# A change to a kernel

A Trainium2 kernel in raw Bass. Each change is traced through the code before it is run; then its result is given, and at the end why.

## The inputs

The reference program's inputs, by name, type and shape:

~~~text
L0_attn_x: float32 [16, 256, 128]
L0_attn_W_theta: float32 [32, 128]
L0_attn_W_phi: float32 [32, 128]
L0_attn_W_g: float32 [128, 128]
L0_ffn_w1_w: float32 [512, 128]
L0_ffn_w1_s: float32 [512]
L0_ffn_w2_w: float32 [512, 128]
L0_ffn_w2_s: float32 [512]
L0_ffn_h1_w: float32 [512, 512]
L0_ffn_h1_s: float32 [512]
L0_ffn_h2_w: float32 [512, 512]
L0_ffn_h2_s: float32 [512]
L0_ffn_w3_w: float32 [128, 512]
L0_ffn_w3_s: float32 [128]
L1_attn_W_Q: float32 [128, 128]
L1_attn_W_K: float32 [128, 128]
L1_attn_W_V: float32 [128, 128]
L1_attn_W_O: float32 [128, 128]
L1_ffn_Wr: float32 [8, 128]
L1_ffn_A: float32 [8, 64, 128]
L1_ffn_Bw: float32 [8, 128, 64]
~~~

## The kernel

This version passes the check below. Parts that the changes do not touch are left out, as marked.

~~~python
from contextlib import ExitStack
from dataclasses import dataclass, field
import numpy as np
import concourse.bass as bass
from concourse import mybir
F32 = mybir.dt.float32
F32R = mybir.dt.float32r
BF16 = mybir.dt.bfloat16
ALU = mybir.AluOpType
ACT = mybir.ActivationFunctionType
AX = mybir.AxisListType.X
NB = 16
S = 256
D = 128
HID = 512
NC = 8
TC = 512
NH = 16
DHEAD = 8
EPS = 1e-5
NEG = -1.0e30
SCALE = float(1.0 / np.sqrt(np.float32(DHEAD)))
PARTS = [(0, 1024), (1024, 2048), (2048, 3072), (3072, 4352), (4352, 5632)]
NEEDED = (1, 3, 5)
@dataclass
class Step:
    name: str
    n: int
    c: int = 0
    j: int = 0
    h: int = 0
    u: int = 0
    g: int = 0
    s: int = 0
    kind: str = ""
    b: int = 0
    b2: int = 0
    i: int = 0
    x: int = 0
    emptied: list = field(default_factory=list)
    emptied2: list = field(default_factory=list)
    given: object = None
    src: object = None
    at: dict = field(default_factory=dict)
    done: float = 0.0
TAKES = {
    "cast_v": [("V", 0.85, 0.95)], "cast_a": [("A", 1.1, 1.2)], "low": [("V", 1.3, 1.4)], "scan": [("A", 1.1, 1.2)],
    "second_parts": [("V", 0.4, 0.5)], "flag": [("P", 0.2, 0.3), ("V", 0.1, 0.15)], "mark": [("P", 0.1, 0.1)],
    "masks": [("G", 2.5, 2.5)],
    "stat": [("V", 1.19, 1.28)], "power": [("G", 1.34, 1.38)], "scaled": [("V", 0.07, 0.15)],
    "norm": [("V", 0.51, 0.6), ("G", 1.54, 1.57)], "norm_v": [("V", 0.75, 0.83)], "norm_a": [("A", 1.54, 1.65)],
    "xtf": [("P", 0.36, 0.6), ("A", 0.48, 0.59), ("V", 0.6, 0.69)], "xta": [("P", 0.36, 0.6), ("A", 0.48, 0.59)],
    "xtp": [("P", 0.36, 0.6), ("A", 0.48, 0.59)],
    "up_first": [("P", 2.7, 2.85)], "up": [("P", 0.92, 1.07)], "silu": [("A", 0.57, 0.68)], "mul": [("V", 0.66, 0.75)],
    "split": [("A", 0.49, 0.6), ("V", 0.6, 0.69)], "hid": [("P", 0.92, 1.07)], "gelu": [("A", 0.69, 0.66)],
    "down": [("P", 0.92, 1.07)], "y": [("A", 0.57, 0.67)], "back": [("P", 0.37, 0.6), ("V", 0.6, 0.68)],
    "fuse": [("P", 0.25, 0.35), ("A", 0.2, 0.3)], "gram": [("P", 0.99, 1.06), ("A", 0.26, 0.36)],
    "half": [("P", 0.5, 0.57), ("A", 0.26, 0.36)], "fold": [("P", 0.5, 0.57), ("A", 0.26, 0.36)],
    "att0": [("P", 1.08, 1.15), ("V", 0.6, 0.68)],
    "table": [("P", 1.1, 1.3), ("V", 0.6, 0.68)], "logit": [("P", 0.37, 0.55), ("V", 0.85, 0.95)],
    "tanh": [("A", 0.09, 0.2)], "gate": [("V", 0.14, 0.23)], "pick": [("G", 2.75, 2.82)], "pick_b": [("G", 1.25, 1.3)],
    "expert": [("P", 0.42, 0.6), ("V", 0.33, 0.41)],
    "qk": [("P", 0.95, 1.02), ("V", 1.9, 2.05)], "turned": [("G", 1.23, 1.27)],
    "cast0": [("A", 0.52, 0.62), ("S", 0.95, 0.95), ("D", 2.5)], "rest0": [("G", 1.11, 1.16)],
    "cast1": [("A", 0.52, 0.62), ("S", 0.95, 0.95), ("D", 2.5)],
    "rest1": [("G", 1.12, 1.16), ("S", 0.95, 0.95), ("D", 2.3)], "reloc": [("S", 2.95, 2.95), ("D", 5.0)],
    "value": [("P", 0.83, 1.05), ("A", 0.48, 0.59)], "vexp": [("A", 0.31, 0.41)], "ones": [("S", 2.4, 2.4), ("D", 6.0)],
    "pass1": [("P", 0.29, 0.46), ("V", 0.868, 0.95)], "peak": [("V", 0.14, 0.22), ("A", 0.13, 0.24), ("G", 0.2, 0.26)],
    "max_out": [("P", 0.22, 0.29), ("V", 0.2, 0.27), ("S", 1.18, 1.18), ("D", 3.8)],
    "pass2": [("P", 0.17, 0.34), ("A", 0.69, 0.81), ("G", 0.59, 0.63)],
    "weigh": [("P", 0.69, 0.78)], "weighed": [("P", 0.69, 0.78), ("A", 0.27, 0.38)],
    "upright": [("P", 0.45, 0.6), ("V", 0.65, 0.73)],
    "flat": [("P", 0.27, 0.44), ("A", 0.27, 0.38)], "proj": [("P", 0.64, 0.71), ("V", 0.33, 0.41)], "store": [("S", 0.9, 0.9)],
    "half_stat": [("V", 0.85, 1.0)], "half_power": [("G", 0.8, 0.8)], "half_norm": [("V", 0.5, 0.6)],
    "half_xt": [("P", 0.3, 0.44), ("A", 0.27, 0.38)], "half_expert": [("P", 0.45, 0.71), ("V", 0.33, 0.42)],
    "half_store": [("S", 0.9, 0.9)],
    "lone": [("P", 0.25, 0.4), ("A", 0.15, 0.2)], "lone_x": [("P", 0.4, 0.55), ("A", 0.15, 0.2)],
    "lone_m": [("P", 0.2, 0.35), ("V", 0.1, 0.16)], "lone_g": [("P", 0.5, 0.6), ("V", 1.0, 1.1)],
    "lone_power": [("G", 0.7, 0.7)], "lone_df": [("V", 0.07, 0.15)],
}
HOPS = {"P": 0.06, "V": 0.04, "A": 0.04, "G": 0.08, "S": 0.05}
COMES = {"stat": [3.5], "cast_v": [5.6, 12.6], "cast_a": [7.1, 8.5, 10.6]}
BESIDE = ("norm",)
TILES = {"pass1": "h", "pass2": "h", "weigh": "q", "weighed": "q", "max_out": "q"}
TABLES = {"silu": "silu", "gelu": "gelu", "pass2": "exp"}
AHEAD = 0.0
STAY = 0.0
WEIGH = 5.9
KEPT = 5
SLOTS = 8
QUEUED = 1.0
LEAD = 20
LONE = 4.0
FILLED = 0.65
QUEUE = [(0, 0), (0, 1), (0, 2), (0, 3), (0, 4), (1, 0), (0, 5), (0, 6), (0, 7),
         (1, 1), (1, 2), (1, 3), (1, 4), (1, 5), (1, 6), (1, 7)]
class Ring:
    def __init__(self, ids):
        self.ids, self.i = list(ids), -1
        self.free = {k: [] for k in self.ids}
    def get(self, order):
        while True:
            for k in range(len(self.ids)):
                i = self.ids[(self.i + 1 + k) % len(self.ids)]
                free = self.free[i]
                if free is not None and order.left(free) <= order.clock["P"] + AHEAD:
                    self.i = self.ids.index(i)
                    self.free[i] = None
                    return i, free
            yield
class Banks:
    def __init__(self, free):
        self.free, self.ids = free, [6, 7]
    def get(self, order):
        while True:
            for i in self.ids:
                free = self.free[i]
                if free is not None and order.left(free) <= order.clock["P"] + AHEAD:
                    self.free[i] = None
                    return i, free
            yield
class Order:
    def __init__(self):
        self.steps, self.count = [], {}
        self.clock = dict.fromkeys("PVAGS", 0.0)
        self.lnr = Ring(range(3))
        self.xtr = Ring(range(2))
        self.bank = [[] for _ in range(8)]
        self.sr = Banks(self.bank)
        self.gr = Ring(range(3))
        self.l0r = Ring(range(1))
        self.moer = Ring(range(2))
        self.xpr = Ring(range(2))
        self.rope = Ring(range(1))
        self.yr = Ring(range(1))
        self.jobs = []
        self.l0_done = set()
        self.queue = list(QUEUE)
        self.ups = 0
        self.opened = False
        self.last_down = {}
        self.dead = []
        self.first = None
        self.turn = {"prep": 0, "reloc": 0, "peaks": 0, "probs": 0, "weigh": 0}
        self.qfree = [None] * KEPT
        self.vfree = [None] * KEPT
        self.otfree = [[], []]
        self.vqfree = [[], []]
        self.vcfree = [[], []]
        self.hmfree = []
        self.pbfree = [[] for _ in range(SLOTS)]
        self.outs = [0] * NC
        self.added, self.picked = set(), {}
        self.into = [0, 0]
# ... lines 155 to 158 left out
    def put(self, name, **k):
        n = self.count.get(name, 0)
        self.count[name] = n + 1
        if name in ("up", "hid", "down"):
            self.into[k["s"]] += 1
            self.lasts = k["s"]
        elif name == "xtf":
            self.into[k["s"]] = 0
        st = Step(name, n, **k)
        self.steps.append(st)
        src = list(st.src) if isinstance(st.src, (list, tuple)) else [st.src]
        if name in ("hid", "down"):
            src = src[st.x:st.x + 2]
        ready = max([s.at["A"] if s.name in ("cast0", "cast1") else s.done for s in src if s is not None]
                    + [self.left(st.emptied)])
        later = self.left(st.emptied2)
        if n < len(COMES.get(name, ())):
            ready = max(ready, COMES[name][n])
        t = ready
        late = name + "_late" if self.dead and name + "_late" in TAKES else name
        if name == "up" and not self.opened:
            late = "up_first"
        for i, (eng, us, *way) in enumerate(TAKES[late]):
            if eng == "D":
                t += us
                continue
            if eng == "P":
                kind = TILES.get(name, "f")
                self.clock["P"] += 0.094 * (kind != self.pe)
                self.pe = kind
            if eng == "A":
                table = "gelu" if name == "tanh" and self.table == "silu" else TABLES.get(name, self.table)
                self.clock["A"] += 1.29 * (table != self.table)
                self.table = table
            if i or name == "up":
                t = max(t, later - 0.45 * (name == "up"))
            s0 = max((ready if name in BESIDE else t) + HOPS[eng], self.clock[eng])
            if eng == "P":
                self.fill(s0)
                self.idle_from = s0 + us
            self.note(eng, s0, s0 + us, name)
            self.clock[eng] = s0 + us
            t = st.at[eng] = s0 + way[0]
        st.done = max([t] + [st.at[e] for e in st.at if name in BESIDE])
        return st
    def fill(self, t):
        free = {b: f for b, f in enumerate(self.bank) if f}
        if not free or not self.opened:
            return
        each = 0.06 if self.count.get("masks") else 0.23
        b = min(free, key=lambda b: self.left(free[b]))
        n = int((t - max(self.idle_from, self.left(free[b]) + 0.06) - 0.15) * FILLED / each)
        if n > 1:
            self.note("P", max(self.idle_from, self.left(free[b]) + 0.06), max(self.idle_from, self.left(free[b]) + 0.06) + each * n, "keep")
            k = self.count.get("keep", 0)
            self.count["keep"] = k + 1
            self.steps.insert(-1, Step("keep", k, x=n, b=b, kind="w" if each > 0.1 else "", emptied=free[b]))
    def note(self, eng, a, z, name):
        pass
    def left(self, steps):
        return max([s.at["A"] if s.name == "pass2" else s.at["V"] - 0.25 if s.name == "logit" else s.done
                    for s in steps or []] + [0.0])
    def add(self, prio, job, tiles="f"):
        self.jobs.append((prio, len(self.steps), job, tiles))
    def run(self):
        while self.jobs:
            n = len(self.steps)
            self.jobs.sort(key=lambda j: ((j[0]() if callable(j[0]) else j[0]) - STAY * (j[3] == self.pe), j[1]))
            for j in list(self.jobs):
                if next(j[2], "end") == "end":
                    self.jobs.remove(j)
                if len(self.steps) > n:
                    break
            else:
                self.clock["P"] += 0.1
                assert self.clock["P"] < 1e4, "no job can go on"
    def until(self, t):
        while self.clock["P"] + AHEAD < t:
            yield
    def single(self):
        while True:
            ok = [b for b in range(6) if self.bank[b] is not None and self.left(self.bank[b]) <= self.clock["P"] + AHEAD]
            if ok:
                b = min(ok, key=lambda b: self.left(self.bank[b]))
                free, self.bank[b] = self.bank[b], None
                return b, free
            yield
    def pair(self, eng):
        while True:
            for b in (4, 2, 0):
                if self.clock[eng] < self.clock["P"] + QUEUED and self.bank[b] is not None and self.bank[b + 1] is not None and self.left(self.bank[b] + self.bank[b + 1]) <= self.clock["P"] + AHEAD:
                    return b
            yield
    def layer_norm(self, kind, c, src):
        i, free = yield from self.lnr.get(self)
        st = self.put("stat", kind=kind, c=c, i=i, emptied=free, src=src)
        yield from self.until(st.done - 0.5)
        st = self.put("power", kind=kind, c=c, i=i, src=st)
        yield from self.until(st.done - 0.3)
        if kind == "n":
            st = self.put("scaled", c=c, i=i, src=st)
        nm = self.put("norm_a" if kind == "n" else "norm", kind=kind, c=c, i=i, src=st)
        yield from self.until(nm.done)
        return i, nm
# ... lines 263 to 285 left out
    def feed(self, s, box):
        p, c = box["ffn"]
        while not self.opened:
            yield
        while p and c not in self.l0_done:
            yield
        i, nm = yield from self.layer_norm("f", c, None)
        b, free = yield from self.sr.get(self)
        xt = self.put("xtf", c=c, s=s, i=i, b=b, emptied=free, src=nm)
        self.lnr.free[i] = [xt]
        self.sr.free[b] = [xt]
        box["xt"] = xt
    def next_feed(self, s):
        if not self.queue:
            return None
        box = {"ffn": self.queue.pop(0)}
        self.add(1, self.begin(box) if box["ffn"] == QUEUE[0] else self.feed(s, box))
        return box
    def rank(self, s):
        return 3 - 0.01 * self.into[s]
    def stream(self, s):
        box = self.next_feed(s)
        while box:
            p, c = box["ffn"]
            first = (p, c) == QUEUE[0]
            while "xt" not in box:
                yield
            xt = box["xt"]
# ... lines 314 to 328 left out
            for j in range(4):
# ... lines 330 to 338 left out
                self.bank[b], self.bank[b2] = [si], [h]
                if last is not None:
                    parts.append(self.put("split", c=c, j=j - 1, s=s, g=0, i=last.i, src=last))
                    self.gr.free[last.i] = [parts[-1]]
# ... lines 343 to 375 left out
            self.add(2.85, self.ending(p, c, b, mm))
        if self.first is None:
            self.first = s
        self.dead.append(mm)
    def ending(self, p, c, b, mm):
        _, free = yield from self.yr.get(self)
        y = self.put("y", c=c, b=b, src=mm, emptied=free)
        self.bank[b] = [y]
        yield from self.until(y.done)
        b, free = yield from self.sr.get(self)
        bk = self.put("back", c=c, b=b, emptied=free, src=y)
        self.sr.free[b] = [bk]
        self.yr.free[0] = [bk]
        self.add(2, self.first_moe(c, bk) if p else self.attn0(c, bk))
    def normed_T(self, kind, c, src):
        yield from self.until(src.done - 0.5)
        i, nm = yield from self.layer_norm(kind, c, src)
        x, xfree = yield from self.xtr.get(self)
        b, free = yield from self.sr.get(self)
        xt = self.put("xta", c=c, i=i, x=x, b=b, emptied=free, emptied2=xfree, src=nm)
        self.lnr.free[i] = [xt]
        self.sr.free[b] = [xt]
        yield from self.until(xt.done)
        return x, xt
# ... lines 400 to 426 left out
    def moe(self, c, src, kind):
# ... lines 428 to 435 left out
        gt = self.put("gate", c=c, i=n, src=gt)
        while kind == "n" and c >= NC - 3 and self.turn["probs"] < NB:
            yield
        wb = self.put("pick", c=c, i=n, src=gt, given=lg)
# ... lines 440 to 449 left out
    def first_moe(self, c, src):
        o = yield from self.moe(c, src, "m")
        yield from self.prepare(c, o)
    def prepare(self, c, src):
        sr = self.sr
        while self.turn["prep"] != c:
            yield
        yield from self.until(src.done - 0.5)
# ... lines 458 to 466 left out
        for side in (1, 0):
            if a is not None:
                yield from self.until(a.at["G"] - 1.0)
            b, free = yield from sr.get(self)
# ... lines 471 to 478 left out
                a = self.put(rest, c=c, g=side, src=a)
        self.rope.free[0] = []
        b, free = yield from sr.get(self)
        va = self.put("value", c=c, x=x, b=b, emptied=free)
        sr.free[b] = [va]
        self.xpr.free[x] = [va]
        for h in range(2):
            self.add(2.5, self.attend(2 * c + h, a, va))
        if c >= NC - 2:
            self.add(LONE, self.lone(c, x, xt))
    def lone(self, c, x, xt):
        while len(self.dead) < 2:
            yield
        sr, i, mm = self.sr, c - NC + 4, xt
        for name in ("lone", "lone_x", "lone_m", "lone_g"):
            yield from self.until(mm.done)
            b, free = yield from sr.get(self)
            mm = self.put(name, c=c, x=x, i=i, b=b, emptied=free, src=mm)
            sr.free[b] = [mm]
            if name == "lone_x":
                self.added.add(c)
        lg = mm
        for name in ("lone_power", "lone_df", "tanh", "gate"):
            yield from self.until(mm.done - 0.3)
            mm = self.put(name, c=c, i=i, src=mm)
        while self.turn["probs"] < 2 * c - 4:
            yield
        self.picked[c] = [self.put("pick", c=c, i=i, src=mm, given=lg), self.put("pick_b", c=c, i=i, src=mm)]
    def opening(self):
        for n in range(KEPT):
            m = 1 if n < 3 else 2
            while len(self.dead) < m:
                yield
            yield from self.until(self.dead[m - 1].done)
            if m == 2:
                self.sr.ids = [6, 7, 5, 4]
            self.qfree[n] = [self.dead[m - 1]]
            self.vfree[n] = [self.put("ones", i=n, x=m, src=self.dead[m - 1])]
    def attend(self, u, prep, va):
        while self.turn["reloc"] != u or self.qfree[u % KEPT] is None:
            yield
        yield from self.until(max(self.left(self.qfree[u % KEPT]), prep.done - 0.5))
        rl = self.put("reloc", u=u, c=u // 2, emptied=self.qfree[u % KEPT], src=prep)
        self.qfree[u % KEPT] = None
        self.turn["reloc"] += 1
        self.add(self.lead, self.peaks(u, rl), "h")
        while self.vfree[u % KEPT] is None:
            yield
        yield from self.until(self.left(self.vfree[u % KEPT]))
        self.put("vexp", u=u, src=va, emptied=self.vfree[u % KEPT])
        self.vfree[u % KEPT] = None
    def lead(self):
        return 5.5 if self.count.get("pass1", 0) < self.count.get("pass2", 0) + LEAD else 6.5
    def peaks(self, u, rl):
        while self.turn["peaks"] != u:
            yield
        yield from self.until(rl.done)
        for i in range(8):
            k = yield from self.pair("V")
            p1 = self.put("pass1", u=u, g=i, src=rl, b=k, emptied=self.bank[k] + self.bank[k + 1])
            self.bank[k] = self.bank[k + 1] = [p1]
            yield
        self.turn["peaks"] += 1
        self.add(5.2, self.maxima(u, p1))
    def maxima(self, u, p1):
        yield from self.until(p1.done - 0.3)
        pk = self.put("peak", u=u, src=p1, emptied=self.hmfree)
        yield from self.until(pk.done)
        b, free = yield from self.sr.get(self)
        mx = self.put("max_out", u=u, b=b, emptied=free, src=pk)
        self.hmfree = [mx]
        self.sr.free[b] = [mx]
        yield from self.until(mx.done)
        self.add(6, self.probs(u, mx), "h")
    def probs(self, u, mx):
        while self.turn["probs"] != u or len(self.dead) < 2:
            yield
        ps = []
        self.add(WEIGH, self.weigher(u, ps), "q")
        for i in range(8):
            while self.pbfree[i % SLOTS] is None:
                yield
            k = yield from self.pair("A")
            p2 = self.put("pass2", u=u, g=i, b=k, src=mx, emptied=self.bank[k] + self.bank[k + 1],
                          emptied2=self.pbfree[i % SLOTS])
            self.pbfree[i % SLOTS] = None
            self.bank[k] = self.bank[k + 1] = [p2]
            ps.append(p2)
            if i < 7:
                yield
        self.qfree[u % KEPT] = [p2]
        self.turn["probs"] += 1
        if u == NB - 1:
            self.sr.ids = [6, 7, 5, 4, 3, 2, 1, 0]
    def weigher(self, u, ps):
        while self.turn["weigh"] != u:
            yield
        for g in range(4):
            while len(ps) < 2 * g + 2:
                yield
            yield from self.until(ps[2 * g + 1].done)
            if g % 2 == 0:
                while self.otfree[u % 2] is None:
                    yield
                b, free = yield from self.sr.get(self)
                w = self.put("weigh", u=u, g=g, b=b, emptied=free)
            else:
                w = self.put("weighed", u=u, g=g, b=b, emptied2=self.otfree[u % 2], src=w)
                self.otfree[u % 2] = [] if g < 3 else None
                self.sr.free[b] = [w]
            self.pbfree[2 * g % SLOTS] = self.pbfree[(2 * g + 1) % SLOTS] = [w]
            if g < 3:
                yield
        self.turn["weigh"] += 1
        self.vfree[u % KEPT] = [w]
        self.add(6.6, self.fin(u, w))
    def fin(self, u, w):
        yield from self.until(w.done)
        while self.vqfree[u % 2] is None:
            yield
        vqfree, self.vqfree[u % 2] = self.vqfree[u % 2], None
        b, free = yield from self.sr.get(self)
        o = self.put("upright", u=u, b=b, emptied=free, emptied2=vqfree, src=w)
        self.sr.free[b] = [o]
        self.otfree[u % 2] = [o]
        while self.vcfree[u % 2] is None:
            yield
        yield from self.until(o.done)
        b, free = yield from self.sr.get(self)
        on = self.put("flat", u=u, b=b, emptied=free, emptied2=self.vcfree[u % 2], src=o)
        self.vqfree[u % 2] = self.sr.free[b] = [on]
        self.vcfree[u % 2] = None
        yield from self.until(on.done)
        while u // 2 >= NC - 2 and u // 2 not in self.added:
            yield
        b, free = yield from self.sr.get(self)
# ... lines 615 to 626 left out
    def half_moe(self, u, src):
# ... lines 628 to 640 left out
        yield from self.until(xt.done)
        while c not in self.picked:
            yield
        pk = self.picked[c][u % 2]
# ... lines 645 to 649 left out
    def lay(self):
        self.add(lambda: self.rank(0), self.stream(0))
        self.add(lambda: self.rank(1), self.stream(1))
        self.add(4, self.opening())
        self.run()
class Once:
    def __init__(self, e, seen=None):
        self.e, self.seen = e, dict(seen or {})
    def wait_ge(self, sem, n):
        if n > 0 and self.seen.get(id(sem), 0) < n:
            self.e.wait_ge(sem, n)
            self.seen[id(sem)] = n
def build(nc, I, out):
    order = Order()
    with ExitStack() as ctx:
        def sb(name, shape, dt=F32):
            return ctx.enter_context(nc.sbuf_tensor(name, shape, dt))
        def sem(name):
            return ctx.enter_context(nc.semaphore(name))
        X = sb("X", [128, 32, D])
        IDN = sb("IDN", [128, 128])
        IDB = sb("IDB", [128, 128], BF16)
        IM = sb("IM", [128, 2, 128], BF16)
        MK = sb("MK", [128, 2, 2, 128], BF16)
        SC = sb("SC", [128, 17])
        TH = sb("TH", [32, 2, 128])
        PG = sb("PG", [128, 128])
        WR = sb("WR", [128, 8])
        WQ = sb("WQ", [128, 3, 128])
        WO = sb("WO", [128, 128])
        COS = sb("COS", [128, S])
        SIN = sb("SIN", [128, S])
        MHALF = sb("MHALF", [128, 4])
        ST = sb("ST", [128, 3, 4, 6])
        MV = sb("MV", [128, 3, 4, 2])
        VE = sb("VE", [128, 3, 4])
        RS = sb("RS", [128, 3, 4])
        NR = sb("NR", [128, 3, 4])
        XN = sb("XN", [128, 3, 4, 128])
        XT = sb("XT", [128, 2, TC])
        TOP = sb("TOP", [128, 4, 2, 8])
        WHO = sb("WHO", [128, 4, 2, 8], mybir.dt.uint32)
        BOTH = sb("BOTH", [1, 4, 2, 2], mybir.dt.uint32)
        DF = sb("DF", [128, 4, 2])
        TT = sb("TT", [128, 4, 2])
        GS = sb("GS", [128, 4, 2, 2])
        PT = sb("PT", [128, 8, 128])
        WT = sb("WT", [128, 2, 128])
        WB = sb("WB", [128, 2, 2, 128])
        MEAN = sb("MEAN", [128, 1])
        LV, LX, LC, LE, LR = (sb(n, [128, 2, 2]) for n in ("LV", "LX", "LC", "LE", "LR"))
        FL = sb("FL", [128, 5])
        FS = sb("FS", [128, 6])
        FI = sb("FI", [1, 1], mybir.dt.int32)
        Y = sb("Y", [128, TC])
        AT = sb("AT", [128, 128])
        CG = sb("CG", [128, 2, 128])
        T1 = sb("T1", [128, 2, 128])
        T2 = sb("T2", [128, 2, 128])
        XP = sb("XP", [128, 2, TC])
        AE = XT[:, 0, :].rearrange("p (k d) -> p k d", k=4)
        BT = XT[:, 1, :].rearrange("p (k d) -> p k d", k=4)
        MASKS = XP[:, 0, :].rearrange("p (k d) -> p k d", k=4)
        RA = sb("RA", [128, 2, TC])
        MX = sb("MX", [128, 2, 4, NH])
        PK = sb("PK", [128, 2, 2, NH])
        HM = sb("HM", [128, 2, 2, NH], BF16)
        MT = sb("MT", [32, 2, S], BF16)
        def staged(stack, name, shape, dt=F32):
            return stack.enter_context(nc.sbuf_tensor(name, shape, dt))
        early = ExitStack()
        W5 = staged(early, "W5", [128, 5632])
        early.close()
        VS = sb("VS", [128, 32, 128])
        CB = sb("CB", [128, 2, 3, TC], BF16)
        first = ExitStack()
        XH, XL, PH_, PL_ = {}, {}, {}, {}
        for s in (order.first, 1 - order.first):
            XH[s] = staged(first, f"XH{s}", [128, TC], F32R)
            XL[s] = staged(first, f"XL{s}", [128, TC], F32R)
            for k in "ab":
                PH_[s, k] = staged(first, f"{k}h{s}", [128, 4 * TC], F32R)
                PL_[s, k] = staged(first, f"{k}l{s}", [128, 4 * TC], F32R)
        G = staged(first, "G", [128, 3, TC])
        WH = staged(first, "WH", [128, 5632], F32R)
        WL = staged(first, "WL", [128, 5632], F32R)
        first.close()
        QS, KS, VA = {}, {}, {}
        for n in range(KEPT):
            QS[n] = sb(f"QS{n}", [128, 8, S], BF16)
            KS[n] = sb(f"KS{n}", [128, 8, S], BF16)
            VA[n] = sb(f"VA{n}", [128, 2, NH, 32])
        PB = sb("PB", [128, SLOTS, 3, 2, 128])
        OT = [sb(f"OT{n}", [128, 2, S]) for n in range(2)]
        VC = sb("VC", [128, 2, S])
        VQ = sb("VQ", [128, 2, 2, 128])
        RC = sb("RC", [128, 2 * NH])
        WBL = sb("WBL", [128, 2, 2, 128])
        PSA = ctx.enter_context(nc.psum_tensor("PSA", [128, 8, 512], F32))
        DQ = nc.dram_tensor("dq", [NB, 6, 2, 8, 8, S], BF16)
        DKK = nc.dram_tensor("dk", [NB, 6, 2, 8, 8, S], BF16)
        s_w = [sem(f"s_w{i}") for i in range(5)]
        s_id, s_sc, s_rest = sem("s_id"), sem("s_sc"), sem("s_rest")
        s_x = [sem(f"s_x{i}") for i in range(NC)]
        s_dk = [[sem(f"s_dq{c}"), sem(f"s_dk{c}")] for c in range(2)]
        s_one = [sem(f"s_one{u}") for u in range(KEPT)]
        s_far = [sem(f"s_far{u}") for u in range(KEPT)]
        s_qs = [sem(f"s_qs{u}") for u in range(KEPT)]
        s_m = [sem(f"s_m{u}") for u in range(KEPT)]
        v_first = sem("v_first")
        a_hm, g_hm = sem("a_hm"), sem("g_hm")
        g_ve = sem("g_ve")
        s_out, p_up_right, p_flat, v_vq, a_vc = (sem(n) for n in ("s_out", "p_up_right", "p_flat", "v_vq", "a_vc"))
        p_xtf, p_up, p_hid, p_down, p_back = (sem(n) for n in ("p_xtf", "p_up", "p_hid", "p_down", "p_back"))
        p_xta, p_fuse, p_gram, p_half, p_fold, p_att0 = (
            sem(n) for n in ("p_xta", "p_fuse", "p_gram", "p_half", "p_fold", "p_att0"))
        p_logit, p_table, p_expert, p_xtp, p_qk = (sem(n) for n in ("p_logit", "p_table", "p_expert", "p_xtp", "p_qk"))
        p_value, p_max, p_pass1, p_pass2, p_weigh = (
            sem(n) for n in ("p_value", "p_max", "p_pass1", "p_pass2", "p_weigh"))
        p_proj, p_flag = sem("p_proj"), sem("p_flag")
        p_half_xt, p_half_expert, a_half_xt = (sem(n) for n in ("p_half_xt", "p_half_expert", "a_half_xt"))
        v_half_stat, v_half_ve, v_half_xn = (sem(n) for n in ("v_half_stat", "v_half_ve", "v_half_xn"))
        g_half_rs = sem("g_half_rs")
        p_lone, a_lone, p_lone_x, a_lone_x, p_lone_m, v_lone = (
            sem(n) for n in ("p_lone", "a_lone", "p_lone_x", "a_lone_x", "p_lone_m", "v_lone"))
        p_lone_g, v_lone_top, v_lone_who, v_lone_both, v_lone_df, g_lone, v_lone_scaled = (
            sem(n) for n in ("p_lone_g", "v_lone_top", "v_lone_who", "v_lone_both", "v_lone_df", "g_lone", "v_lone_scaled"))
        a_xh, a_silu, a_gelu, a_hi, a_y, a_wh = (sem(n) for n in ("a_xh", "a_silu", "a_gelu", "a_hi", "a_y", "a_wh"))
        a_xn, a_xt, a_fuse, a_gram, a_half, a_fold, a_tanh = (
            sem(n) for n in ("a_xn", "a_xt", "a_fuse", "a_gram", "a_half", "a_fold", "a_tanh"))
        a_xp, a_value, a_vexp, a_prob, a_ot, a_scan, a_cast = (
            sem(n) for n in ("a_xp", "a_value", "a_vexp", "a_prob", "a_ot", "a_scan", "a_cast"))
        v_stat, v_nr, v_xn, v_xl, v_h, v_lo, v_x = (
            sem(n) for n in ("v_stat", "v_nr", "v_xn", "v_xl", "v_h", "v_lo", "v_x"))
        v_wh, v_wl, v_sec, v_flag = (sem(n) for n in ("v_wh", "v_wl", "v_sec", "v_flag"))
        v_top, v_who, v_both, v_df, v_gs, v_table = (sem(n) for n in ("v_top", "v_who", "v_both", "v_df", "v_gs", "v_table"))
        v_turn, v_mx, v_peak, v_mt, v_rc = (sem(n) for n in ("v_turn", "v_mx", "v_peak", "v_mt", "v_rc"))
        g_c, g_rs, g_xn, g_wb, g_turn, g_rest, g_sel = (
            sem(n) for n in ("g_c", "g_rs", "g_xn", "g_wb", "g_turn", "g_rest", "g_sel"))
        xin = I["x"].rearrange("b (c p) d -> p (b c) d", p=128)
        xout = out.rearrange("b (c p) d -> p (b c) d", p=128)
        n_w4 = 10 * 16
        n_dk = 6 * 16
        def bank(i):
            return PSA[:, i, :]
        def chunk(c):
            return X[:, 4 * c:4 * c + 4, :].rearrange("p a d -> p (a d)")
        def summed(i, h):
            return WB[:, i, h, :] if i < 2 else WBL[:, i - 2, h, :]
        def cut(t, k):
            return t[:, TC * k:TC * k + TC]
        nth_down, k = {}, 0
        for st in order.steps:
            if st.name == "down" and st.x:
                k += 1
                nth_down[id(st)] = k
        x_age, ages, nth_x, k = {}, {}, {}, 0
        for st in order.steps:
            ages[id(st)] = x_age.get(st.c, 0)
            if st.name in ("back", "att0", "expert", "proj", "half_expert"):
                k += 1
                x_age[st.c] = nth_x[id(st)] = k
        def emptied(w, steps):
            for st in steps:
# ... lines 814 to 867 left out
                elif st.name == "upright":
                    w.wait_ge(v_vq, m)
                elif st.name == "flat":
                    w.wait_ge(a_vc, m)
                else:
                    assert False, st.name
        def wh_done(w, part):
            w.wait_ge(v_wh, 1 + (part > 3))
            w.wait_ge(a_wh, min(part, 3))
        def ffns_dead(w, n):
            for st in order.dead[:n]:
                w.wait_ge(p_down, nth_down[id(st)])
        def tensor(e, w, steps, lo):
            def term(o, col, hi, low, part, first, last):
                e.matmul(o, WH[:, col:col + 128], hi, start=first, stop=False)
                if lo:
                    w.wait_ge(v_wl, NEEDED[part])
                    e.matmul(o, WL[:, col:col + 128], hi, start=False, stop=False)
                return e.matmul(o, WH[:, col:col + 128], low, start=False, stop=last)
            for st in steps:
# ... lines 888 to 909 left out
                elif st.name == "hid":
                    H, L = PH_[st.s, "ab"[g]], PL_[st.s, "ab"[g]]
# ... lines 912 to 919 left out
                elif st.name == "down":
                    H, L = PH_[st.s, "a"], PL_[st.s, "a"]
# ... lines 922 to 942 left out
                elif st.name == "gram":
# ... lines 944 to 946 left out
                    for h in range(2):
                        for j in range(2):
                            R = XN[:, st.i, 2 * h + j, :]
# ... lines 950 to 973 left out
                elif st.name == "logit":
# ... lines 975 to 977 left out
                    for h in range(2):
                        t = e.matmul(PSA[:, b, 8 * h:8 * h + 8],
                                     XT[:, st.x, 256 * h:256 * h + 1].to_broadcast([128, 128]), WR[:, :],
                                     start=True, stop=True)
                    t.then_inc(p_logit, 1)
# ... lines 983 to 1010 left out
                elif st.name == "lone_m":
                    w.wait_ge(a_lone_x, st.src.n + 1)
                    w.wait_ge(g_c, 6)
                    emptied(w, st.emptied)
                    e.matmul(PSA[:, b, 0:2], MEAN[:, 0:1].to_broadcast([128, 128]), LX[:, st.i - 2, :], start=True,
                             stop=True).then_inc(p_lone_m, 1)
                elif st.name == "lone_g":
                    w.wait_ge(v_lone, st.src.n + 1)
                    emptied(w, st.emptied)
                    for h in range(2):
                        C = LC[:, st.i - 2, h:h + 1]
                        e.matmul(PSA[:, b, 16 * h:16 * h + 8], C.to_broadcast([128, 128]), WR[:, :], start=True, stop=True)
                        t = e.matmul(PSA[:, b, 16 * h + 8:16 * h + 9], C.to_broadcast([128, 128]), C, start=True, stop=True)
                    t.then_inc(p_lone_g, 1)
                elif st.name == "table":
                    w.wait_ge(s_rest, n_w4)
                    emptied(w, st.emptied)
                    for k in range(4):
                        R = slice(64 * st.x, 64 * st.x + 64)
# ... lines 1030 to 1050 left out
                elif st.name == "pass1":
                    K, Q = KS[u % KEPT], QS[u % KEPT]
# ... lines 1053 to 1068 left out
                elif st.name == "keep":
# ... lines 1070 to 1073 left out
                    for _ in range(st.x):
                        ID = IDN if early else IDB
                        e.matmul(PSA[:, b, 0:128], ID[:, :], ID[:, :], start=True, stop=True)
                elif st.name == "max_out":
                    w.wait_ge(g_hm, st.src.n + 1)
                    emptied(w, st.emptied)
                    T = PSA[0:32, b, 0:128].bitcast(BF16)
# ... lines 1081 to 1084 left out
                elif st.name == "pass2":
                    K, Q = KS[u % KEPT], QS[u % KEPT]
# ... lines 1087 to 1096 left out
                elif st.name in ("weigh", "weighed"):
# ... lines 1098 to 1101 left out
                    for k in range(2):
                        for v in range(4):
                            P = PB[:, (2 * g + v // 2) % SLOTS, :, v % 2, :]
# ... lines 1105 to 1116 left out
                elif st.name == "flat":
                    w.wait_ge(v_vq, st.src.n + 1)
                    emptied(w, st.emptied)
                    for h in range(2):
# ... lines 1121 to 1129 left out
        def vector(e, w):
            for st in order.steps:
# ... lines 1132 to 1209 left out
                elif st.name == "table":
                    w.wait_ge(p_table, n + 1)
                    e.tensor_tensor(PT[:, st.x::2, :], PSA[:, b, :].rearrange("p (k d) -> p k d", k=4),
                                    IDN[:, :].rearrange("p (o d) -> p o d", o=1).to_broadcast([128, 4, 128]),
                                    ALU.add).then_inc(v_table, 1)
                elif st.name == "logit":
# ... lines 1216 to 1237 left out
                    w.wait_ge(v_half_stat, 2 * n + 1)
                    for j in range(2):
                        t = e.bn_aggr(MV[:, i, j, :], ST[:, i, j, :])
                    t.then_inc(v_half_stat, 1)
                    w.wait_ge(v_half_stat, 2 * n + 2)
                    e.tensor_scalar(VE[:, i, 0:2], MV[:, i, 0:2, 1], EPS, None, ALU.add).then_inc(v_half_ve, 1)
                elif st.name == "half_norm":
                    w.wait_ge(g_half_rs, n + 1)
                    for j in range(2):
                        t = e.tensor_scalar(XN[:, i, j, :], X[:, 2 * u + j, :], MV[:, i, j, 0:1], RS[:, i, j:j + 1],
                                            ALU.subtract, ALU.mult)
                    t.then_inc(v_half_xn, 1)
                elif st.name == "lone_m":
                    w.wait_ge(p_lone_m, n + 1)
                    w.wait_ge(a_lone_x, st.src.n + 1)
                    e.tensor_tensor(LC[:, i - 2, :], LX[:, i - 2, :], PSA[:, b, 0:2], ALU.subtract).then_inc(v_lone, 1)
                elif st.name == "lone_g":
                    w.wait_ge(p_lone_g, n + 1)
                    for h in range(2):
                        e.max(TOP[:, i, h, :], PSA[:, b, 16 * h:16 * h + 8]).then_inc(v_lone_top, 1)
                    e.tensor_scalar(LE[:, i - 2, :], PSA[:, b, 8:25:16], 1.0 / 128, EPS, ALU.mult, ALU.add).then_inc(
                        v_lone_df, 1)
                    for h in range(2):
                        w.wait_ge(v_lone_top, 2 * n + h + 1)
                        e.max_index(WHO[:, i, h, :], TOP[:, i, h, :], PSA[:, b, 16 * h:16 * h + 8]).then_inc(v_lone_who, 1)
                    w.wait_ge(v_lone_who, 2 * n + 2)
                    e.tensor_copy(BOTH[:, i, :, :], WHO[0:1, i, :, 0:2]).then_inc(v_lone_both, 1)
                    e.tensor_tensor(DF[:, i, :], TOP[:, i, :, 0], TOP[:, i, :, 1], ALU.subtract).then_inc(v_lone_df, 1)
                elif st.name == "lone_df":
                    w.wait_ge(g_lone, st.src.n + 1)
                    w.wait_ge(v_lone_df, 2 * n + 2)
                    e.tensor_tensor(DF[:, i, :], DF[:, i, :], LR[:, i - 2, :], ALU.mult).then_inc(v_lone_scaled, 1)
                elif st.name == "half_expert":
                    w.wait_ge(p_half_expert, n + 1)
                    w.wait_ge(v_x, ages[id(st)])
                    half = X[:, 2 * u:2 * u + 2, :].rearrange("p a d -> p (a d)")
                    e.tensor_tensor(half, PSA[:, b, 0:256], half, ALU.add).then_inc(v_x, 1)
                elif st.name == "qk":
                    w.wait_ge(p_qk, n + 1)
                    w.wait_ge(s_rest, n_w4)
                    w.wait_ge(g_rest, 2 * n)
                    for k, T in enumerate((COS, SIN)):
                        T = T[:, :].rearrange("p (o s) -> p o s", o=1).to_broadcast([128, 2, S])
                        e.tensor_tensor(RA[:, k, :].rearrange("p (h s) -> p h s", h=2),
                                        bank(b).rearrange("p (h s) -> p h s", h=2), T, ALU.mult).then_inc(v_turn, 1)
                    w.wait_ge(v_turn, 3 * n + 2)
                    e.stream_shuffle(RA[:, 1, :], RA[:, 1, :], [r ^ 8 for r in range(32)]).then_inc(v_turn, 1)
                elif st.name == "pass1":
                    w.wait_ge(p_pass1, n + 1)
                    e.tensor_reduce(MX[:, u % 2, 1:4, :].rearrange("p t (l g) -> p l t g", l=2)[:, :, :, g],
                                    PSA[:, b:b + 2, 0:384].rearrange("p l (t k) -> p l t k", t=3), AX,
                                    ALU.max).then_inc(v_mx, 1)
                elif st.name == "peak":
                    w.wait_ge(v_mx, st.src.n + 1)
                    w.wait_ge(g_c, 3)
                    w.wait_ge(g_hm, n - 1)
                    e.tensor_reduce(PK[:, u % 2, :, :], MX[:, u % 2, :, :].rearrange("p (q k) h -> p q h k", k=2), AX,
                                    ALU.max).then_inc(v_peak, 1)
                elif st.name == "max_out":
                    w.wait_ge(p_max, n + 1)
                    if u >= 2:
                        w.wait_ge(s_m[(u - 2) % KEPT], 32 * ((u - 2) // KEPT + 1))
                    e.tensor_copy(MT[:, u % 2, :], PSA[0:32, b, 0:128].bitcast(BF16)).then_inc(v_mt, 1)
                elif st.name == "upright":
                    O = bank(b).rearrange("p (m r) -> p m r", r=16)
                    w.wait_ge(p_up_right, n + 1)
                    e.reciprocal(RC[:, :], O[:, :, 8]).then_inc(v_rc, 1)
                    w.wait_ge(v_rc, n + 1)
                    for s in st.emptied2:
                        w.wait_ge(p_flat, s.n + 1)
                    e.tensor_tensor(VQ[:, u % 2, :, :].rearrange("p t (m r) -> p (t m) r", r=8), O[:, :, 0:8],
                                    RC[:, :].rearrange("p (m o) -> p m o", o=1).to_broadcast([128, 2 * NH, 8]),
                                    ALU.mult).then_inc(v_vq, 1)
        def scalar(e, w):
            for st in order.steps:
                n, c, b, i, u, g = st.n, st.c, st.b, st.i, st.u, st.g
                if st.name == "norm_a":
                    w.wait_ge(v_nr, st.src.n + 1)
                    for j in range(4):
                        t = e.activation(XN[:, i, j, :], X[:, 4 * c + j, :], ACT.Identity, bias=NR[:, i, j:j + 1],
                                         scale=RS[:, i, j:j + 1])
                    t.then_inc(a_xn, 1)
                elif st.name == "xtf":
                    w.wait_ge(p_xtf, n + 1)
                    e.activation(XH[st.s][:, :], bank(b), ACT.Copy).then_inc(a_xh, 1)
                elif st.name == "silu":
                    w.wait_ge(p_up, 2 * n + 1)
                    w.wait_ge(s_sc, 16)
                    for s in st.emptied:
                        w.wait_ge(v_lo, s.n + 1)
                    e.activation(G[:, i, :], bank(b), ACT.Silu, scale=SC[:, st.j:st.j + 1]).then_inc(a_silu, 1)
                elif st.name == "gelu":
                    w.wait_ge(p_hid, n + 1)
                    k = 8 + 4 * g + st.j
                    e.activation(bank(b), bank(b), ACT.Gelu, scale=SC[:, k:k + 1]).then_inc(a_gelu, 1)
                elif st.name == "split":
                    dst = "aba"[g]
                    if g == 0:
                        w.wait_ge(v_h, st.src.n + 1)
                    else:
                        w.wait_ge(a_gelu, st.src.n + 1)
                    e.activation(cut(PH_[st.s, dst], st.j), G[:, i, :] if g == 0 else bank(b), ACT.Copy).then_inc(a_hi, 1)
                elif st.name == "y":
                    w.wait_ge(p_down, nth_down[id(st.src)])
                    w.wait_ge(p_back, n)
                    e.activation(Y[:, :], bank(b), ACT.Copy, scale=SC[:, 16:17]).then_inc(a_y, 1)
                elif st.name == "cast_a":
                    a, z = PARTS[st.j]
                    w.wait_ge(s_w[st.j], 16)
                    e.activation(WH[:, a:z], W5[:, a:z], ACT.Copy).then_inc(a_wh, 1)
                elif st.name == "scan":
                    a, z = PARTS[st.j]
                    w.wait_ge(v_wl, st.j + 1)
                    e.activation(W5[:, a:z], WL[:, a:z].bitcast(F32), ACT.Abs,
                                 accum_out=FL[:, st.j:st.j + 1]).then_inc(a_scan, 1)
                elif st.name == "xta":
                    w.wait_ge(p_xta, n + 1)
                    w.wait_ge(p_table, 2)
                    for s in st.emptied2:
                        w.wait_ge({"att0": p_att0, "expert": p_expert, "half_expert": p_half_expert}[s.name], s.n + 1)
                    e.activation(XT[:, st.x, :], bank(b), ACT.Copy).then_inc(a_xt, 1)
                elif st.name == "half_xt":
                    w.wait_ge(p_half_xt, n + 1)
                    for s in st.emptied2:
                        w.wait_ge({"expert": p_expert, "half_expert": p_half_expert}[s.name], s.n + 1)
                    e.activation(XT[:, st.x, 0:256], PSA[:, b, 0:256], ACT.Copy).then_inc(a_half_xt, 1)
                elif st.name == "lone":
                    w.wait_ge(p_lone, n + 1)
                    e.activation(LV[:, i - 2, :], PSA[:, b, 0:2], ACT.Copy).then_inc(a_lone, 1)
                elif st.name == "lone_x":
                    w.wait_ge(p_lone_x, n + 1)
                    e.activation(LX[:, i - 2, :], PSA[:, b, 0:2], ACT.Copy).then_inc(a_lone_x, 1)
                elif st.name == "fuse":
                    w.wait_ge(p_fuse, n + 1)
                    e.activation(AT[:, :], PSA[:, b, 0:128], ACT.Copy, scale=float(1.0 / np.sqrt(128.0))).then_inc(
                        a_fuse, 1)
                elif st.name == "gram":
                    w.wait_ge(p_gram, n + 1)
# ... lines 1376 to 1442 left out
        def gpsimd(e, w):
# ... lines 1444 to 1447 left out
            for st in order.steps:
# ... lines 1449 to 1481 left out
                elif st.name in ("pick", "pick_b"):
# ... lines 1483 to 1493 left out
                    for k, to in enumerate((summed(i, h), WT[:, h, :])):
                        t = e.tensor_tensor(to, PT[:, bass.ds(who[2 * h + k], 1), :].rearrange("p o d -> p (o d)"),
                                            GS[:, i, h, k:k + 1].to_broadcast([128, 128]), ALU.mult)
                    t.then_inc(g_wb, 1)
                    w.wait_ge(g_wb, 4 * n + 2 * h + 1)
# ... lines 1499 to 1508 left out
                elif st.name == "pass2":
                    P = PB[:, n % SLOTS, 0:2, :, :].rearrange("p t l q -> p (t l) q")
# ... lines 1511 to 1513 left out
        def sync(e, w):
# ... lines 1515 to 1529 left out
            def spread(st, part):
                for h in range(2):
                    to = (DQ, DKK)[st.g][2 * st.c + h, places[st.g][part]].rearrange("t l w g s -> (l w g) t s")
                    m = to.shape[1]
                    e.dma_start(to, CB[:, st.g, part, S * h:S * h + S].rearrange("p (o s) -> p o s", o=1).to_broadcast(
                        [128, m, S])).then_inc(s_dk[st.c % 2][st.g], 16)
            for st in order.steps:
# ... lines 1537 to 1579 left out
        def _(e):
            sync(e, Once(e))
        @block.tensor
        def _(e):
            w = Once(e)
            tensor(e, w, order.steps[:split], True)
            w.wait_ge(v_flag, 1)
            some = e.value_load(FI[0:1, 0:1], min_val=0, max_val=128)
            with e.If(some < 1):
                tensor(e, Once(e, w.seen), order.steps[split:], False)
            with e.Else():
                tensor(e, Once(e, w.seen), order.steps[split:], True)
        @block.vector
        def _(e):
            vector(e, Once(e))
        @block.scalar
        def _(e):
            scalar(e, Once(e))
        @block.gpsimd
        def _(e):
            gpsimd(e, Once(e))
def kernel(**inputs):
# ... lines 1602 to 1604 left out
    T = lambda a: np.ascontiguousarray(a.T)
    def rows(a):
        return np.ascontiguousarray(a.reshape(-1, 128, a.shape[1]).transpose(1, 0, 2).reshape(128, -1))
# ... lines 1608 to 1635 left out
    half = (np.tile(far.reshape(6, S), (1, 8)).view(np.uint32) + 0x8000 >> 16).astype(np.uint16)
# ... lines 1637 to 1644 left out
    I = {k: nc.dram_tensor(f"in_{k}", v.shape, mybir.dt.from_np(v.dtype), kind="ExternalInput").ap()
         for k, v in arrays.items()}
    out = nc.dram_tensor("out_0", (NB, S, D), F32, kind="ExternalOutput").ap()
# ... lines 1648 to 1651 left out
~~~

## The check

Each version is built for the chip and then run in the instruction-level simulator with its race detector on. The run must end, and the outputs must be finite and agree with the reference within bounds. A version can fail by a data race, a semaphore race, a deadlock, NaN or inf, wrong values, a read of memory that it has not written, or a refusal by the build. The simulator fills memory that was never written with NaN and refuses most reads of bytes that still belong to an earlier tile.

## Change 1, to the kernel above

~~~diff
--- before.py
+++ after.py
@@ -85,7 +85,7 @@
 TABLES = {"silu": "silu", "gelu": "gelu", "pass2": "exp"}
 AHEAD = 0.0
 STAY = 0.0
-WEIGH = 5.9
+WEIGH = 6.5
 KEPT = 5
 SLOTS = 8
 QUEUED = 1.0
@@ -743,7 +743,7 @@
         OT = [sb(f"OT{n}", [128, 2, S]) for n in range(2)]
         VC = sb("VC", [128, 2, S])
         VQ = sb("VQ", [128, 2, 2, 128])
-        RC = sb("RC", [128, 2 * NH])
+        RC = sb("RC", [128, 2, 2 * NH])
         WBL = sb("WBL", [128, 2, 2, 128])
         PSA = ctx.enter_context(nc.psum_tensor("PSA", [128, 8, 512], F32))
         DQ = nc.dram_tensor("dq", [NB, 6, 2, 8, 8, S], BF16)
@@ -1301,12 +1301,13 @@
                 elif st.name == "upright":
                     O = bank(b).rearrange("p (m r) -> p m r", r=16)
                     w.wait_ge(p_up_right, n + 1)
-                    e.reciprocal(RC[:, :], O[:, :, 8]).then_inc(v_rc, 1)
+                    w.wait_ge(v_vq, n - 1)
+                    e.reciprocal(RC[:, u % 2, :], O[:, :, 8]).then_inc(v_rc, 1)
                     w.wait_ge(v_rc, n + 1)
                     for s in st.emptied2:
                         w.wait_ge(p_flat, s.n + 1)
                     e.tensor_tensor(VQ[:, u % 2, :, :].rearrange("p t (m r) -> p (t m) r", r=8), O[:, :, 0:8],
-                                    RC[:, :].rearrange("p (m o) -> p m o", o=1).to_broadcast([128, 2 * NH, 8]),
+                                    RC[:, u % 2, :].rearrange("p (m o) -> p m o", o=1).to_broadcast([128, 2 * NH, 8]),
                                     ALU.mult).then_inc(v_vq, 1)
         def scalar(e, w):
             for st in order.steps:
~~~

### Trace

1. Hunks in order. `WEIGH = 6.5` alters the priority of the `weigher` jobs, which emit `weigh`/`weighed` (buffers PB, VA, OT; `sr` banks). `RC` grows from [128, 32] to [128, 2, 32] fp32 and moves `WBL`. In `upright` on VectorE, `w.wait_ge(v_vq, n - 1)` is added, and both RC operands become `RC[:, u % 2, :]`.

2. When does WEIGH first act? `self.add(WEIGH, self.weigher(u, ps), "q")` runs only in `probs`, after `while self.turn["probs"] != u or len(self.dead) < 2`. Every step before both FFN streams end is emitted as before, so `order.first` and the staged buffers in front of it keep their layout.

3. Can the later weigher stall the planner? `run` sorts by priority but tries each job until one emits a step, so 6.5 defers without excluding. At u=0, `probs` (6) fills slots 0 to 7 and the weigher may wait behind it. At u=1, i=0, `while self.pbfree[i % SLOTS] is None` yields, so the weigher gets its turn and sets slots 0 and 1 to [w]. For u=15 the slots come from weigher 14, which needs `otfree[0]` from upright 12. That needs `vqfree[0]` from flat 10, then `vcfree` from the projection of 8, which lies below the `NC - 2` condition (8//2 = 4). The later condition needs `lone_x`, up to which its job needs only `dead`, banks and time. At 6.5 the tie with `lead` is broken by age. No resource edge is added.

4. Does the new order overtake a buffer? PB: pass2 carries `emptied2=self.pbfree[i % SLOTS]`, and eight per u make `n % SLOTS` equal i. VA: `vfree[u % KEPT] = [w]` is set at the last weighed and consumed by `vexp` through `emptied`. OT: g=1 carries `otfree[u % 2]`, None from the end of u until upright u, so weigher u+2 cannot enter early. These lists come from the new schedule itself. The body of `emptied` is partly left out, but the step kinds in each list are the old ones.

5. Could the engines deadlock on a new interleaving? All queues are cut from one `order.steps`, and the printed `src` and `emptied` waits name steps already placed. For `upright`, PE and ScalarE producers precede it in that list. A cross-engine cycle would need a wait on a later step; none is printed.

6. MX has two halves, and pass1 of u+2 writes the half that peak u reads. Does deferral put that write first? `maxima` has priority 5.2 against 5.5 or 6.5 for peaks, and eight pass1 of u+1 lie between. Peak u becomes eligible at `p1.done - 0.3`; the weigher's rank affects neither. Both VectorE accesses stay in queue order, and MT still waits `s_m[(u - 2) % KEPT]`.

7. RC by hand. n=0: wait −1 is skipped by `n > 0`; the reciprocal writes RC[0]; `v_rc >= 1`; the multiply reads RC[0]; v_vq becomes 1. n=1: wait 0 is skipped; RC[1] is fresh. n=2: v_vq >= 1, so multiply 0, the last reader of RC[0], is complete. n=8: v_vq >= 7 covers multiply 6. n=15: v_vq >= 14 covers multiply 13, the last user of RC[1].

8. Does n equal u? `fin` jobs share 6.6 and are tried oldest first, after in-order weighers. Upright u+2 needs flat u and the OT half upright u released; upright u+1 has its weighed earlier, and the one late hold (projection of 12, 13) blocks flat 14, 15, not their uprights. Two consecutive uprights thus have opposite parity, and n−1 suffices.

9. Can the new wait be met wrongly or never? v_vq's only printed increment is this multiply, one per upright, on the waiting engine's own earlier instruction. VectorE is strict FIFO per the Trainium skill's TensorE page, and the target lies behind in that queue. The skill's VectorE page warns that DRAIN does not secure a same-engine read-after-write; `w.wait_ge(v_rc, n + 1)` still separates reciprocal and multiply.

10. Operands: `RC[:, u % 2, :]` is [128, 32], as is `O[:, :, 8]`; the broadcast becomes [128, 32, 8] like `O[:, :, 0:8]`. Each instruction has one PSUM tensor input, and output and scalars are fp32.

11. Space. The growth is 128 bytes. Persistent buffers through MT sum to 58952, VS and CB bring 81480; the attention side ends near 177992. The staged side ends at 206408, under the roughly 212992 usable, and is allocated before RC. WBL now spans 175944 to 177992, still inside staged WH (161352 to 183880), dead once both FFNs are, which `lone` and `probs` require. The `pick` waits are partly left out; the aliased buffer is unchanged.

12. Weighing: no fault found. The riskiest new access is the reciprocal's reuse of an RC half, closed by `w.wait_ge(v_vq, n - 1)`. Residual doubt is the reordered schedule meeting a partly unprinted wait. The forecast is a pass.

Verdict before the run: it passes the check (chance of passing: 90 in 100).

### Result

The version failed with a data race.

~~~text
RaceCondition: Single-core race (core 0)
WRITE(HM) without proper synchronization with prior op READ(HM) which is Pool instruction #369, but this WRITE is only synchronized with Pool instructions through #360.
Prior Instruction I-17326 :  PL TensorTensor wait:S[a_hm]>=10 out=[dt.bfloat16@HM_set+16:[[64, 128], [32, 2], [1, 16]]] in=[dt.float32@PK_set+32:[[64, 128], [1, 32]], dt.bfloat16@HM_set:[[64, 128], [32, 2], [1, 16]]] op=AluOpType.add  update:S[g_hm]++1
Current Instruction I-15728 : ACT Activation wait:S[v_peak]>=11 out=[dt.bfloat16@HM_set:[[64, 128], [32, 2], [1, 16]]] in=[dt.float32@PK_set:[[64, 128], [1, 32]], 0, -1, 0] func=ActivationFunctionType.Copy  update:S[a_hm]++1
~~~

## Trying a fix

The write is ScalarE's step of peak 10 (`v_peak`>=11); the unsynchronized read is Pool's step of peak 9 (`a_hm`>=10, #369), and its cover ends at #360. HM has no half per u. `maxima` puts `peak` with `emptied=self.hmfree`, but replaces that list only after `max_out`, so peak 10 may be placed while max_out 9 still waits for `pk.done` or a bank. Its list then names max_out 8, and max_out 9 would read overwritten values. VectorE's `g_hm` wait for n - 1 = 9 covers Pool only through peak 8. `WEIGH = 6.5` set it off by reordering; likely banks stay held longer. The repair must reserve HM until its reader is placed; a hardware wait alone could not restore that order. Holding peak u also exposes MX, so pass1 of u+2 must follow it.

~~~diff
--- before.py
+++ after.py
@@ -531,5 +531,5 @@
         return 5.5 if self.count.get("pass1", 0) < self.count.get("pass2", 0) + LEAD else 6.5
     def peaks(self, u, rl):
-        while self.turn["peaks"] != u:
+        while self.turn["peaks"] != u or self.count.get("peak", 0) < u - 1:
             yield
         yield from self.until(rl.done)
@@ -543,5 +543,8 @@
     def maxima(self, u, p1):
         yield from self.until(p1.done - 0.3)
+        while self.hmfree is None:
+            yield
         pk = self.put("peak", u=u, src=p1, emptied=self.hmfree)
+        self.hmfree = None
         yield from self.until(pk.done)
         b, free = yield from self.sr.get(self)
~~~

Peak 10 can now be placed only after max_out 9, whose list it carries; PE's `g_hm` wait for 10 in that step covers Pool's peak 9. The second guard needs peak u - 2 before pass1 of u, so an MX half is read before reuse. Neither guard should stall the planner: max_out needs only its peak, time and a bank. No memory is added. The schedule moves again, so a partly unprinted wait is the remaining risk. Chance of passing: 80 in 100.

The patched version passed the check.

The run confirms that the two hunks together pass; the patched version was not run on a chip. The patch cures the fault, and peak u+1 gives up the freedom to be placed before max_out u. The need for the MX guard is unproven. That longer-held banks delayed max_out is a guess, and the closure rests on ScalarE's left-out peak wait. The try went too far in ruling out a hardware wait: ScalarE's peak 10 waiting for max_out 9 would also order the accesses to HM, but it would wait on a step placed later and so could deadlock.

## Why change 1 failed

The deciding rule is in the code and the message: a free list is good for one writer, and, where the next writer has no other wait for the last reader of that writer's data, must be withheld until that reader is placed. Before the change the same lines stood in `maxima`, and only the schedule kept each max_out ahead of the next peak. A chip could be harmed, since the Trainium skill's architecture page calls unsynchronised access between independent engines a real hazard.

The trace in hindsight. No step visited HM or `hmfree`. Step 6 came closest, but tested only MX and MT, and said "the weigher's rank affects neither". That is too broad, since weigher steps move the P clock, on which `until` tests the eligibility of the peak. The step also leaves out the rest of the `maxima` job: between peak and max_out it needs `self.sr.get(self)`, the same banks the weigher takes and keeps from `weigh` to `weighed`.

Step 4 said "These lists come from the new schedule itself" and assumed that each list was fresh. Comparing `self.hmfree` with `self.pbfree[i % SLOTS] = None` and `self.vfree[u % KEPT] = None` would have shown a list that stays in place across yields after its use. Step 5 asked only about deadlock and does not close the gap: waits on already placed steps can avoid a deadlock yet name too old a step. Step 12 called the RC reuse the riskiest new access; the fault lay in the reordered schedule, which it left as residual doubt.

The RC counts in step 7 hold, and the patched version keeps them with the change in `WEIGH`.

To carry over. When a change reorders a planned schedule, check for every buffer slot guarded by a free list that the list is taken away on use and restored by the last reader; a list left in place lets the next writer carry a stale wait.
